# A change to a kernel

A Trainium2 kernel in Tile for eight cores. Each change is traced through the code before it is run; then its result is given, and at the end why.

## The inputs

From the reference program:

~~~python
kernel_name = 'mk_perceiver_d1_seqx_r2_522e7c'
~~~

The reference program's inputs, by name, type and shape, before any split over the cores:

~~~text
x: bfloat16 [1, 256, 512]
ctx_1024: bfloat16 [1, 25088, 512]
L0_xattn_Wq: bfloat16 [512, 512]
L0_xattn_Wk: bfloat16 [512, 512]
L0_xattn_Wv: bfloat16 [512, 512]
L0_xattn_gq: bfloat16 [32]
L0_xattn_bq: bfloat16 [32]
L0_xattn_gk: bfloat16 [32]
L0_xattn_bk: bfloat16 [32]
L0_xattn_Wp: bfloat16 [512, 512]
L0_xattn_bp: bfloat16 [512]
L0_attn_qkv_w: bfloat16 [512, 1536]
L0_attn_qkv_b: bfloat16 [1536]
L0_attn_out_w: bfloat16 [512, 512]
L0_attn_out_b: bfloat16 [512]
L0_ffn_ln_g: bfloat16 [512]
L0_ffn_ln_b: bfloat16 [512]
L0_ffn_router_w: bfloat16 [512, 8]
L0_ffn_up_W: bfloat16 [8, 512, 2048]
L0_ffn_up_b: bfloat16 [8, 2048]
L0_ffn_down_W: bfloat16 [8, 2048, 512]
L0_ffn_down_b: bfloat16 [8, 512]
L0_ffn_spec0_W: bfloat16 [2, 2048, 2048]
L0_ffn_spec0_b: bfloat16 [2, 2048]
L0_ffn_ln0_g: bfloat16 [2, 2048]
L0_ffn_ln0_b: bfloat16 [2, 2048]
L0_ffn_spec1a_W: bfloat16 [2, 2048, 1024]
L0_ffn_spec1a_b: bfloat16 [2, 1024]
L0_ffn_spec1b_W: bfloat16 [2, 1024, 2048]
L0_ffn_spec1b_b: bfloat16 [2, 2048]
L0_ffn_ln1_g: bfloat16 [2, 2048]
L0_ffn_ln1_b: bfloat16 [2, 2048]
L0_ffn_spec2_W: bfloat16 [2, 2048, 2048]
L0_ffn_spec2_b: bfloat16 [2, 2048]
~~~

## The kernel

This version passes the check below. Parts that the changes do not touch are left out, as marked.

~~~python
from contextlib import ExitStack
import ml_dtypes
import numpy as np
import concourse.bass as bass
from concourse import mybir
BF = mybir.dt.bfloat16
F32 = mybir.dt.float32
I32 = mybir.dt.int32
ACT = mybir.ActivationFunctionType
OP = mybir.AluOpType
ALL = ("core_a", "core_b", "hbm")
GRP = [list(range(8))]
AX = mybir.AxisListType.X
def input_shard_spec():
    p = "L0_ffn_"
    s = {"ctx_1024": (None, ALL, None)}
    s[p + "up_W"] = (None, None, ALL)
    s[p + "up_b"] = (None, ALL)
    s[p + "down_W"] = (None, ALL, None)
    for n in ("spec0_W", "spec1a_W", "spec1b_W", "spec2_W"):
        s[p + n] = (None, None, ALL)
    for n in ("spec0_b", "ln0_g", "ln0_b", "spec1a_b", "spec1b_b", "ln1_g", "ln1_b", "spec2_b"):
        s[p + n] = (None, ALL)
    return s
def kernel(tc, ins, outs):
    nc = tc.nc
    V, S, P, G, D = nc.vector, nc.scalar, nc.tensor, nc.gpsimd, nc.sync
# ... lines 28 to 35 left out
    tri = np.tile((np.arange(32)[:, None] <= np.arange(32)[None, :]).astype(np.float32), (4, 1))
    msk = np.broadcast_to((np.arange(8)[None, :] < np.arange(8)[:, None]).astype(np.float32)[:, None, :], (8, 128, 8)).copy()
    cst = np.concatenate([np.eye(128, dtype=np.float32), cen, tri], 1).astype(ml_dtypes.bfloat16)
    cst_d = nc.inline_tensor(cst, name="cst_c")
# ... lines 40 to 42 left out
    with es:
        W = es.enter_context(tc.sbuf_pool(name="persist", bufs=1))
        def T(shape, dt=BF, name=None):
            return W.tile(shape, dt, name=name)
        def rsqrt(pool, xin, yout, shape, iters, tag, flat=False):
            y = pool.tile(shape, F32, name=tag + "_y", tag=tag + "_y")
            t = pool.tile(shape, F32, name=tag + "_t", tag=tag + "_t")
            fl = (lambda a: a.rearrange("p a b -> p (a b)")) if flat else (lambda a: a)
            xin, yout, y, t = fl(xin), fl(yout), fl(y[:]), fl(t[:])
            V.tensor_scalar(y.bitcast(I32), xin.bitcast(I32), -0.5, float(0x5F3759DF), OP.mult, OP.add)
            for i in range(iters):
                V.scalar_tensor_tensor(t, y, -0.5, y, OP.mult, OP.mult)
                V.tensor_mul(t, t, xin)
                V.scalar_tensor_tensor(yout if i == iters - 1 else y, t, 1.5, y, OP.add, OP.mult)
        wpT = T([128, 4, 512], name="wpT")
        warm = T([128, 512], name="warm")
# ... lines 59 to 75 left out
        ones5 = T([128, 128], name="ones5")
        mw = {n: T([128, 8 if n in ("up", "down") else 2, k, w], name=n) for n, k, w in
              (("up", 4, 256), ("spec1a", 16, 128), ("spec0", 16, 256), ("spec1b", 8, 256), ("spec2", 16, 256), ("down", 2, 512))}
        R = {}
        es.enter_context(tc.manual_schedule(engines={mybir.EngineType.PE, mybir.EngineType.DVE, mybir.EngineType.Pool,
                                                     mybir.EngineType.Activation, mybir.EngineType.SP}))
        st1 = ExitStack()
        A = st1.enter_context(tc.sbuf_pool(name="s1", bufs=1))
        wkv = A.tile([128, 4, 2, 512], BF, name="wkv")
        qT = [A.tile([128, 2, 256], BF, name="qT%d" % j) for j in range(2)]
        PS = st1.enter_context(tc.psum_pool(name="ps1", bufs=1))
        mtn = iter(range(1000))
        def mt(bank, dt=F32, name="mt"):
            return PS.tile([128, 512] if dt == F32 else [128, 4, 128], dt, name="%s%d" % (name, mtn.__next__()), offset=2048 * bank)
        a0 = ExitStack()
        A0 = a0.enter_context(tc.sbuf_pool(name="s0", bufs=1))
        xn_ = A0.tile([128, 2, 512], BF, name="xnat")
        wk_n = [A0.tile([128, 2, 512], BF, name="wk_n"), mw["down"][:, 0]]
        wq_n = [A0.tile([128, 2, 512], BF, name="wq_n"), mw["down"][:, 1]]
        gr = A0.tile([4, 4, 32], BF, name="gr")
        rows = A.tile([80, 128], BF, name="rows")
        cT = [A.tile([128, 4, 512], BF, name="cT%d" % c, tag="cT%d" % c) for c in range(6)]
        cTs = A.tile([128, 4, 128], BF, name="cTs")
# ... lines 99 to 103 left out
        def load_chunk(c):
            D.dma_start_transpose(out=cT[c][:], in_=ctx[0, 512 * c:512 * c + 512])
        D.dma_start(out=xn_[:], in_=x[0].rearrange("(t p) c -> p t c", p=128))
        S.dma_start(out=cstt[:], in_=cst_d[:])
        def load_qk(j):
            for t, n in ((wq_n, "Wq"), (wk_n, "Wk")):
                D.dma_start(out=t[j] if j else t[j][:], in_=xa(n)[256 * j:256 * j + 256].rearrange("(o p) c -> p o c", p=128))
        def load_v(j):
            D.dma_start_transpose(out=wkv[:, :, j, 256:], in_=xa("Wv")[j * 256:j * 256 + 256])
# ... lines 113 to 125 left out
        wqT = A.tile([128, 4, 512], BF, name="wqT")
        xlT = A.tile([128, 4, 256], BF, name="xlT")
        def prep_w(nat, dst, bank, j, k, evac):
            ps = mt(bank)
            for c in range(2):
                for o in range(2):
                    P.matmul(ps[:, c * 256 + o * 128:c * 256 + o * 128 + 128], lhsT=nat[j][:, o, (2 * k + c) * 128:(2 * k + c) * 128 + 128],
                             rhs=cent, start=c == 0 and o == 0, stop=True, skip_group_check=True)
            evac(dst[:, 2 * k:2 * k + 2], ps[:].rearrange("p (c n) -> p c n", c=2))
        def wq_dst(j):
            return wqT[:, :, 256 * j:256 * j + 256]
        def wk_dst(j):
            return wkv[:, :, j, :256]
        xst = A0.tile([128, 2, 6], F32, name="xst")
        xmv = A0.tile([128, 2, 2], F32, name="xmv")
        xln = A0.tile([128, 2, 512], BF, name="xln")
# ... lines 142 to 147 left out
        ps = [mt(4 + t, BF) for t in range(2)]
# ... lines 149 to 152 left out
        for k in range(2):
            prep_w(wq_n, wq_dst(0), k, 0, k, S.copy)
        for i in range(1):
            P.matmul(wps[:], lhsT=warm[:, :128], rhs=warm[:], start=True, stop=True)
        ss4 = A0.tile([128, 3, 16], F32, name="ss4")
        sq4 = A0.tile([128, 3, 512], BF, name="sq4")
        r4 = A0.tile([128, 3, 16], F32, name="r4")
        n4 = [(A if i == 2 else A0).tile([128, 512], BF, name="n4_%d" % i) for i in range(3)]
        def cTile(u):
            p, t = divmod(u, 25)
            return cTs[:] if t == 24 else cT[t // 4][:, :, (t % 4) * 128:(t % 4) * 128 + 128]
        def kv_mm(ps, u):
            for c in range(4):
                for g in range(4):
                    P.matmul(ps[32 * g:32 * g + 32], lhsT=cTile(u)[:, c, 32 * g:32 * g + 32], rhs=wkv[:, c, u // 25],
                             start=c == 0, stop=c == 3, tile_position=(0, 32 * g), skip_group_check=True)
        def q_mm(ps, j):
            for t in range(2):
                for c in range(4):
                    P.matmul(ps[:, t * 256:t * 256 + 256], lhsT=xlT[:, c, t * 128:t * 128 + 128], rhs=wqT[:, c, 256 * j:256 * j + 256],
                             start=c == 0 and t == 0, stop=c == 3, skip_group_check=True)
        def half_mm(ps, a, o):
            for u in (a, a + 1):
                for c in range(4):
                    P.matmul(ps[:, (u - a) * 256:(u - a) * 256 + 256], lhsT=cTile(u)[:, c], rhs=wkv[:, c, 0, o:o + 256],
                             start=c == 0 and u == a, stop=c == 3, skip_group_check=True)
        kvt = {}
        def kv_tile(a):
            kvt[a] = A.tile([128, 2, 512], BF, name="kv%d" % a, tag="kv", bufs=8)
            return kvt[a]
        kh_t = {}
        def khtile(a):
            kh_t[a] = A.tile([128, 4, 128], BF, name="kh%d" % a, tag="kh", bufs=5)
            return kh_t[a]
        h32 = lambda a: a.rearrange("p (h d) -> p h d", d=32)
        prep_w(wk_n, wk_dst(0), 6, 0, 0, V.tensor_copy)
        prep_w(wk_n, wk_dst(0), 2, 0, 1, S.copy)
        gps = mt(7, BF, "gps")
        P.transpose(gps[:, 0, :4], gr[:].rearrange("a b d -> a (b d)"), ident[:4, :4])
# ... lines 192 to 194 left out
        xve = A.tile([128, 2], F32, name="xve")
# ... lines 196 to 202 left out
        def kv_step(u, bank=7, e=None):
            if u % 2 == 0:
                kv_tile(u)
            ps = mt(bank)
            kv_mm(ps, u)
            (e or V.tensor_copy)(kvt[u - u % 2][:, u % 2], ps[:])
        def red4(i):
            V.tensor_reduce(out=ss4[:, i], in_=sq4[:, i].rearrange("p (h d) -> p h d", d=32), axis=AX, op=OP.add)
        def newton(x_, y_, u_, o_):
            ops = [lambda: V.tensor_scalar(y_.bitcast(I32), x_.bitcast(I32), -0.5, float(0x5F3759DF), OP.mult, OP.add)]
            for i in range(2):
                ops += [lambda: V.scalar_tensor_tensor(u_, y_, -0.5, y_, OP.mult, OP.mult),
                        lambda: V.tensor_mul(u_, u_, x_),
                        lambda i=i: V.scalar_tensor_tensor(o_ if i else y_, u_, 1.5, y_, OP.add, OP.mult)]
            return ops
        def mul4(i, t):
            c = slice(256 * t, 256 * t + 256)
            V.tensor_tensor(out=h32(n4[i][:, c]), in0=h32(p4[i][:, c]), in1=r4[:, i, 8 * t:8 * t + 8].unsqueeze(2).to_broadcast([128, 8, 32]), op=OP.mult)
        def tr4(i, bank):
            ps = mt(bank, BF)
            for j in range(4):
                P.transpose(ps[:, j], n4[i][:, j * 128:j * 128 + 128], ident)
            return ps
        fl = lambda a: a.rearrange("p a b -> p (a b)")
        red4(0)
        for t in range(2):
            S.activation(r4[:, 0, 8 * t:8 * t + 8], ss4[:, 0, 8 * t:8 * t + 8], ACT.Abs_reciprocal_sqrt, bias=xve[:, t:t + 1], scale=1 / 32)
        red4(1)
        S.activation(r4[:, 1], ss4[:, 1], ACT.Abs_reciprocal_sqrt, bias=eps[:, 0:1], scale=1 / 32)
        S.activation(sq4[:, 2], p4[2][:], ACT.Square)
        S.activation(dum[:], r4[0:1, 1, 0:1], ACT.Sigmoid)
        pv0 = mt(5)
        half_mm(pv0, 0, 256)
        for t in range(2):
            mul4(0, t)
        ps = tr4(0, 3)
        S.activation(qT[0][:].rearrange("p j (t q) -> p t j q", t=2), ps[:].rearrange("p (t j) q -> p t j q", t=2), ACT.Identity,
                     bias=gqs[:, 1:2], scale=gqs[:, 0:1])
        for t in range(2):
            mul4(1, t)
        ps = tr4(1, 2)
        red4(2)
        V.tensor_scalar(khtile(0)[:], ps[:], gk, bk, OP.mult, OP.add)
        S.copy(kv_tile(0)[:, :, 256:], pv0[:].rearrange("p (u n) -> p u n", u=2))
        kv_tile(2)
        kv_step(4, 7, S.copy)
        V.tensor_scalar(ss4[:, 2], ss4[:, 2], 1 / 32, 1e-5, OP.mult, OP.add)
        y4, u4 = [A0.tile([128, 16], F32, name=n) for n in ("y4", "u4")]
        for o in newton(ss4[:, 2], y4[:], u4[:], r4[:, 2]):
            o()
        kv_step(5, 6)
        for t in range(2):
            mul4(2, t)
        a0.close()
        A1 = st1.enter_context(tc.sbuf_pool(name="s1b", bufs=1, reuse_waits="tile"))
        sq_t, ss_t, rs_t, kr_t = {}, {}, {}, {}
        def k_sq(a, e=None):
            sq_t[a] = A1.tile([128, 2, 256], BF, name="sq%d" % a, tag="sq", bufs=2)
            (e or G.tensor_mul)(sq_t[a][:], kvt[a][:, :, :256], kvt[a][:, :, :256])
        def k_red(a):
            s_ = a // 4
            if a % 4 == 0:
                ss_t[s_] = A1.tile([128, 3, 16], F32, name="ss%d" % s_, tag="ss", bufs=2)
                if a == 48:
                    V.memset(ss_t[s_][:], 32.0)
            V.tensor_reduce(out=ss_t[s_][:, (a // 2) % 2], in_=sq_t[a][:].rearrange("p u (h d) -> p (u h) d", d=32), axis=AX, op=OP.add)
        def newton_ops(s_):
            rs_t[s_] = A1.tile([128, 3, 16], BF, name="rs%d" % s_, tag="rs", bufs=3)
            y = A1.tile([128, 48], F32, name="ny", tag="ny", bufs=2)
            w = A1.tile([128, 48], F32, name="nu", tag="nu", bufs=2)
            n = 2
            x_ = fl(ss_t[s_][:, :2])
            return [lambda: V.tensor_scalar(x_, x_, 1 / 32, 1e-5, OP.mult, OP.add)] + newton(
                fl(ss_t[s_][:, :n]), y[:, :16 * n], w[:, :16 * n], fl(rs_t[s_][:, :n]))
        def norm(src, r, name, dma=True, eng=G):
            kn = A1.tile([128, 2, 256], BF, name="kn" + name, tag="kn", bufs=3)
            r = r[:].rearrange("p (u h) -> p u h", u=2)
            for u in range(2):
                eng.tensor_tensor(out=h32(kn[:, u]), in0=h32(src[:, u, :256]), in1=r[:, u].unsqueeze(2).to_broadcast([128, 8, 32]), op=OP.mult)
            if not dma:
                return kn
            kr = A1.tile([128, 4, 128], BF, name="kr" + name, tag="kr", bufs=3)
            D.dma_start_transpose(out=kr[:], in_=kn[:].rearrange("p u n -> p (u n)"))
            return kr
        def k_norm(a, eng=G):
            kr_t[a] = norm(kvt[a], rs_t[a // 4][:, (a // 2) % 2], str(a), a != 4, eng)
        def k_pe(a, bank):
            ps = mt(bank, BF)
            for j in range(4):
                P.transpose(ps[:, j], kr_t[a][:, j // 2, (j % 2) * 128:(j % 2) * 128 + 128], ident)
            kr_t[a] = ps
        def k_fin(a):
            V.tensor_scalar(khtile(a)[:], kr_t[a][:], gk, bk, OP.mult, OP.add)
        ats, ot = {}, {}
        xi = [0]
        def s_row(u):
            kh = kh_t[u - u % 2]
            X = []
            for _ in range(2):
                X.append(PS.tile([128, 2, 512], F32, name="sp%d" % xi[0], offset=4096 * (xi[0] % 3)))
                xi[0] += 1
            for jj in range(2):
                for g in range(4):
                    r = slice(32 * g, 32 * g + 32)
                    P.matmul(X[g // 2][:, g % 2, jj * 256:jj * 256 + 256], lhsT=kh[r, 2 * (u % 2) + jj], rhs=qT[u // 25][r, jj],
                             start=True, stop=True, tile_position=(32 * g, 0))
            if u in (4, 5):
                at = ats[u] = mw["spec2"][:, u - 4, :8].rearrange("p (k a) n -> p k (a n)", a=2)
            else:
                at = ats[u] = A1.tile([128, 4, 512], BF, name="at%d" % u, tag="at", bufs=6)
            for i in range(2):
                S.activation(at[:, 2 * i:2 * i + 2], X[i][:], ACT.Sigmoid)
        def av(u):
            jp, t = divmod(u, 25)
            if t == 0:
                ot[jp] = PS.tile([128, 2, 256], F32, name="OT%d" % jp, offset=6 * 2048)
            vv = kvt[u - u % 2]
            for jj, g in [(jj, 2 * gg + g) for gg in range(2) for jj in range(2) for g in range(2)] if u == 49 else [(jj, g) for jj in range(2) for g in range(4)]:
                P.matmul(ot[jp][32 * g:32 * g + 32, jj], lhsT=vv[:, u % 2, 256 + (4 * jj + g) * 32:256 + (4 * jj + g) * 32 + 32],
                         rhs=ats[u][:, g, jj * 256:jj * 256 + 256], start=t == 0 and jj == 0, stop=t == 24,
                         tile_position=(0, 32 * g), skip_group_check=True)
            if t == 24:
                (S.copy if jp else V.tensor_copy)(osb[:, :, 2 * jp:2 * jp + 2].rearrange("p s j q -> p j s q"), ot[jp][:].rearrange("p j (s q) -> p j s q", s=8))
        def load_rest():
            n = 0
            yield lambda: D.dma_start(out=xown[:], in_=x[0, bass.ds(pid * 32, 32), :])
            for key, ap in (("bp", xa("bp").rearrange("(a p) -> a p", p=128)),
                            ("ob", la("out_b").rearrange("(a p) -> a p", p=128)),
                            ("lng", f("ln_g").rearrange("(a p) -> a p", p=128)),
                            ("lnb", f("ln_b").rearrange("(a p) -> a p", p=128)),
                            *[(k, f(k).rearrange("e (i p) -> (e i) p", p=128)) for k in
                              ("up_b", "spec0_b", "ln0_g", "ln0_b", "spec1a_b", "spec1b_b", "ln1_g", "ln1_b", "spec2_b")]):
                m = ap.shape[0]
                yield lambda n=n, m=m, ap=ap: D.dma_start(out=rows[n:n + m], in_=ap)
                R[key] = n
                n += m
            R["n"] = n
            yield lambda: D.dma_start(out=mask[:], in_=msk_d[bass.ds(pid, 1)].rearrange("a p r -> (a p) r"))
            yield lambda: D.dma_start(out=idf[:], in_=idf_d[:])
            yield lambda: D.dma_start(out=rw[:], in_=f("router_w").rearrange("(c p) e -> p c e", p=128))
        def load_big():
            for h in range(2):
                yield lambda h=h: D.dma_start_transpose(out=wpT[:, :, 256 * h:256 * h + 256], in_=xa("Wp")[256 * h:256 * h + 256])
            for h in range(4):
                yield lambda h=h: D.dma_start(out=qkvw[:, h], in_=la("qkv_w")[128 * h:128 * h + 128])
            for j in range(4):
                yield lambda j=j: D.dma_start(out=outw[32 * j:32 * j + 32], in_=la("out_w")[128 * j:128 * j + 128].rearrange("(g d) n -> d g n", g=4))
            for e in (1, 5, 0, 4, 2, 6, 3, 7):
                yield lambda e=e: D.dma_start(out=mw["up"][:, e], in_=f("up_W")[e].rearrange("(c p) n -> p c n", p=128))
            for n, h in (("spec1a", 2), ("spec0", 4), ("spec1b", 2), ("spec2", 4)):
                k = mw[n].shape[2] // h
                for e in range(2):
                    for i in range(h):
                        yield lambda n=n, e=e, i=i, k=k: D.dma_start(out=mw[n][:, e, i * k:i * k + k], in_=f(n + "_W")[e, i * k * 128:(i + 1) * k * 128].rearrange("(k p) n -> p k n", p=128))
            for e in (3, 7, 2, 0, 4, 6, 1, 5):
                yield lambda e=e: D.dma_start(out=mw["down"][:, e], in_=f("down_W")[e].rearrange("(i p) n -> p i n", p=128))
        loads, bigs = list(load_rest()), list(load_big())
        def next_load(q):
            if q:
                q.pop(0)()
        load_chunk(3)
        for o in loads:
            o()
        qk1 = A.tile([128, 2, 256], BF, name="qk1")
        nops = {}
        def newt(s_, i, j):
            if s_ not in nops:
                nops[s_] = newton_ops(s_)
            for o in nops[s_][i:j]:
                o()
        def early(h):
            m = h % 4
            if m == 3 and 7 <= h < 49:
                k_fin(h + 1)
            elif m == 0 and 8 <= h < 48:
                k_fin(h + 2)
            elif h == 5:
                k_fin(6)
            if h == 24:
                V.tensor_scalar(qT[1][:].rearrange("p j (t q) -> p t j q", t=2), R["q1"][:].rearrange("p (t j) q -> p t j q", t=2),
                                gqs[:, 0:1], gqs[:, 1:2], OP.mult, OP.add)
        def late(h):
            m, s_ = h % 4, h // 4 + 1
            if h == 1:
                newt(1, 0, 4)
            elif m == 2 and 2 < h < 44:
                k_red(h + 6)
            elif m == 3 and s_ <= 11:
                if 3 < h < 43:
                    k_red(h + 7)
                if h > 3:
                    newt(s_ + 1, 0, 3)
            elif m == 0 and 4 <= h <= 44:
                newt(s_, 3, 8)
                k_norm(4 * s_)
                if 4 * s_ + 2 < 50:
                    k_norm(4 * s_ + 2)
            elif h == 9:
                G.tensor_mul(sqq, qk1[:], qk1[:])
            elif h == 13:
                V.tensor_reduce(out=ssq[:], in_=sqq.rearrange("p u (h d) -> p (u h) d", d=32), axis=AX, op=OP.add)
                for t in range(2):
                    V.tensor_scalar(ssq[:, 8 * t:8 * t + 8], ssq[:, 8 * t:8 * t + 8], 1 / 32, xve[:, t:t + 1], OP.mult, OP.add)
            elif h in (17, 21):
                for o in nq1[:4] if h == 17 else nq1[4:]:
                    o()
                if h == 21:
                    R["q1"] = norm(qk1, rsq, "q1")
        sqq = mw["spec2"][:, 0, 8:10]
        ssq, yq, uq = [A.tile([128, 16], F32, name=n) for n in ("ssq", "yq", "uq")]
        rsq = A.tile([128, 16], BF, name="rsq")
        nq1 = newton(ssq[:], yq[:], uq[:], rsq[:])
        rsum = W.tile([128, 2, 4], F32, name="rsum")
        rmean = W.tile([128, 2, 4], BF, name="rmean")
        xTc = W.tile([128, 4, 32], F32, name="xTc")
        obc = W.tile([128, 4], F32, name="obc")
        mx = W.tile([128, 32], F32, name="mx")
        def centre_weights(k, w):
            for c in range(4):
                yield lambda c=c: V.tensor_reduce(out=rsum[:, k, c:c + 1], in_=w[:, c], axis=AX, op=OP.add)
            yield lambda: V.tensor_scalar(rsum[:, k], rsum[:, k], 1 / 512, None, OP.mult)
            yield lambda: V.tensor_copy(rmean[:, k], rsum[:, k])
            for c in range(4):
                yield lambda c=c: V.tensor_scalar(w[:, c], w[:, c], rsum[:, k, c:c + 1], None, OP.subtract)
        def col(k, i=0, m=1):
            return cols[:, R[k] + i:R[k] + i + m]
        def own_rows():
            n = R["n"]
            ps = mt(7, BF, "rowps")
            P.transpose(ps[:, 0, :n], rows[:n], ident[:n, :n])
            V.tensor_copy(cols[:, :n], ps[:, 0, :n])
        def own_x():
            ps = mt(7, BF, "xops")
            for c in range(4):
                P.transpose(ps[:, c, :32], xown[:, c * 128:c * 128 + 128], ident[:32, :32])
            V.tensor_tensor(out=xTp[:], in0=ps[:, :, :32], in1=col("bp", 0, 4).unsqueeze(2).to_broadcast([128, 4, 32]), op=OP.add)
            V.tensor_copy(xb[:, :4], xTp[:])
            V.tensor_copy(xb[:, 4, :4], col("ob", 0, 4))
        def own_mean():
            ps = mt(7, F32, "xmean")
            for c in range(4):
                P.matmul(ps[:, :32], lhsT=ones5[:], rhs=xb[:, c], start=c == 0, stop=c == 3)
            for c in range(4):
                P.matmul(ps[:, 32:33], lhsT=ones5[:], rhs=xb[:, 4, c:c + 1], start=False, stop=c == 3, skip_group_check=True)
            V.tensor_copy(mo[:], ps[:, 32:33])
            V.tensor_tensor(out=xTc[:], in0=xTp[:], in1=ps[:, :32].unsqueeze(1).to_broadcast([128, 4, 32]), op=OP.subtract)
            V.tensor_scalar(mx[:], ps[:, :32], mo[:], None, OP.add)
            V.tensor_scalar(obc[:], col("ob", 0, 4), mo[:], None, OP.subtract)
        xb = A.tile([128, 5, 32], BF, name="xb")
        mo = A.tile([128, 1], F32, name="mo")
        prep = [o for k, w in enumerate((wpT, outw)) for o in centre_weights(k, w)]
        for h in range(50):
            if h not in (5, 6, 7):
                s_row(h)
            for a in {7: (0, 1), 8: (2, 3), 9: (4,), 46: (41, 42), 47: (43, 44), 48: (45, 46), 49: (47,)}.get(h, (h - 5,) if h >= 10 else ()):
                av(a)
            early(h)
            u = h + 9
            if h == 0:
                kv_step(6)
                k_sq(4)
                ps = tr4(2, 6)
                V.tensor_scalar(khtile(2)[:], ps[:], gk, bk, OP.mult, OP.add)
                k_red(4)
            elif h == 1:
                kv_step(7)
                k_sq(6, V.tensor_mul)
                kv_step(8, 6, S.copy)
                k_red(6)
            elif h == 2:
                kv_step(9)
                prep_w(wk_n, wk_dst(1), 6, 1, 0, S.copy)
                newt(1, 4, 8)
                k_norm(4, V)
                k_norm(6)
                k_sq(8, V.tensor_mul)
            elif h == 3:
                kv_tile(10)
                ps = mt(7)
                kv_mm(ps, 10)
                prep_w(wk_n, wk_dst(1), 6, 1, 1, S.copy)
                k_pe(4, 5)
                k_fin(4)
                V.tensor_copy(kvt[10][:, 0], ps[:])
                k_red(8)
            elif h == 4:
                kv_step(11)
                s_row(5)
                ps = mt(6)
                half_mm(ps, 2, 256)
                k_sq(10, V.tensor_mul)
                k_red(10)
                newt(2, 0, 3)
                V.tensor_copy(kvt[2][:, :, 256:], ps[:].rearrange("p (u n) -> p u n", u=2))
                kv_step(12)
            elif h == 5:
                s_row(6)
                kv_step(13)
                prep_w(wq_n, wq_dst(1), 6, 1, 0, V.tensor_copy)
                k_sq(12)
                kv_step(14)
                prep_w(wq_n, wq_dst(1), 6, 1, 1, S.copy)
            elif h == 6:
                s_row(7)
                kv_step(15)
                ps = mt(6)
                q_mm(ps, 1)
                S.copy(qk1[:].rearrange("p t n -> p (t n)"), ps[:])
                k_sq(14)
            elif u < 50:
                kv_step(u)
                if u % 2 or u == 49:
                    k_sq(u - 1)
            late(h)
            if h == 5:
                load_v(1)
            if h in (3, 6):
                load_chunk(4 + h // 6)
            if h == 9:
                D.dma_start_transpose(out=cTs[:, :, :64], in_=ctx[0, 3072:3136])
            if h >= 5 and h not in (6, 9):
                for _ in range(2 if h > 42 else (1, 2, 1, 1)[h % 4] if h > 15 else (0, 2, 1, 1)[h % 4]):
                    next_load(bigs)
            if h > 41:
                if h < 45:
                    (own_rows, own_x, own_mean)[h - 42]()
                else:
                    for _ in range(5):
                        if prep:
                            prep.pop(0)()
        while bigs:
            next_load(bigs)
        for u in (48, 49):
            av(u)
        st1.close()
        def bcast(pairs, kind):
            with tc.collective(replica_groups=GRP, shared_outs=[d for d, _, _ in pairs], sems=1) as cc:
                (r,) = cc.sems
                tot = 0
                for d, s, pat in pairs:
                    kw = dict(sizes=pat[1]) if pat[1] else {}
                    kw[kind] = pat[0]
                    tot += cc.remote_dma_broadcast_einops(d, s, remote_sem=r, **kw)
                cc.wait_inc(r, tot, acquire=[d for d, _, _ in pairs])
        AG = ("R p f -> S p R f", None)
        A2A = ("R p S f -> S p R f", None)
        W2 = es.enter_context(tc.sbuf_pool(name="late", bufs=1, reuse_waits="tile"))
        dnb = W2.tile([8, 512], BF, name="dnb")
        D.dma_start(out=dnb[:], in_=f("down_b")[:])
        PX = es.enter_context(tc.psum_pool(name="ps2", bufs=1, reuse_waits="tile"))
        C = es.enter_context(tc.sbuf_pool(name="s2r", bufs=1, reuse_waits="tile"))
        s2 = ExitStack()
        B = s2.enter_context(tc.sbuf_pool(name="s2", bufs=1, reuse_waits="tile"))
        qb = B.tile([1, 1536], BF, name="qb")
        D.dma_start(out=qb[:], in_=la("qkv_b").rearrange("(a c) -> a c", a=1))
        pn = iter(range(1000))
        def pt(name, bank, shape=(128, 4, 32), dt=F32):
            return PX.tile(list(shape), dt, name="%s_%d" % (name, next(pn)), offset=2048 * bank)
        def dummies(n, bank=7):
            ps = pt("wps", bank, (128, 512))
            for _ in range(n):
                P.matmul(ps[:], lhsT=warm[:, :128], rhs=warm[:], start=True, stop=True)
        bcast([(oall[:], osb[:].rearrange("p s j q -> p s (j q)"), A2A)], "rearrange")
        dummies(4)
        ps = pt("osum", 0)
        for r in range(8):
            P.matmul(ps[:].rearrange("p j q -> p (j q)"), lhsT=ident, rhs=oall[:, r], start=r == 0, stop=r == 7)
        oT = B.tile([128, 4, 32], BF, name="oT")
        V.tensor_copy(oT[:], ps[:])
        def proj(w, n, src, name, off=0, bank=2):
            ps = pt(name, bank, (128, n, 32))
            for o in range(n):
                for c in range(4):
                    P.matmul(ps[:, o], lhsT=w[:, c, off + o * 128:off + o * 128 + 128], rhs=src[:, c],
                             start=o == 0 and c == 0, stop=c == 3, skip_group_check=True)
            return ps
        def bc4(a):
            return a.unsqueeze(1).to_broadcast([128, 4, 32])
        def cb(k, i=0, m=4):
            return col(k, i, m).unsqueeze(2).to_broadcast([128, m, 32])
        def variance(d, name):
            q = B.tile([128, 4, 32], BF, name=name + "q")
            V.tensor_mul(q[:], d[:], d[:])
            ps = pt(name + "v", 1, (128, 32))
            for c in range(4):
                P.matmul(ps[:], lhsT=ones5[:], rhs=q[:, c], start=c == 0, stop=c == 3)
            return ps
        def mean_of(k, src):
            ps = pt("pm", 0, (128, 32))
            for c in range(4):
                P.matmul(ps[:], lhsT=rmean[:, k, c:c + 1].to_broadcast([128, 128]), rhs=src[:, c], start=c == 0, stop=c == 3)
            return ps
        ps = proj(wpT, 4, oT, "wp")
        pm1 = mean_of(0, oT)
        d1 = B.tile([128, 4, 32], F32, name="d1")
        V.tensor_tensor(out=d1[:], in0=ps[:], in1=xTc[:], op=OP.add)
        v1 = variance(d1, "l1")
        r1 = B.tile([128, 32], F32, name="r1")
        S.activation(r1[:], v1[:], ACT.Abs_reciprocal_sqrt, bias=eps[:, 0:1])
        mt1 = C.tile([128, 32], F32, name="mt1")
        V.tensor_tensor(out=mt1[:], in0=pm1[:], in1=mx[:], op=OP.add)
        pk = [pt("pk", b, (128, 128)) for b in (2, 0)]
        pv, pq = pt("pv", 3, (128, 128)), pt("pq", 1)
        def tok_bias(ps, off):
            for j in range(4):
                P.matmul(ps[32 * j:32 * j + 32], lhsT=ones[:1, :32], rhs=qb[:, off + j * 128:off + j * 128 + 128], start=True, stop=False,
                         tile_position=(0, 32 * j), skip_group_check=True)
        def tok_proj(ps, off):
            for c in range(4):
                for j in range(4):
                    P.matmul(ps[32 * j:32 * j + 32], lhsT=xl[:, c], rhs=qkvw[:, c, off + j * 128:off + j * 128 + 128], start=False, stop=c == 3,
                             tile_position=(0, 32 * j), skip_group_check=True)
        def feat_proj(ps, off):
            for j in range(4):
                P.matmul(ps[:, j], lhsT=qb[:, off + j * 128:off + j * 128 + 128], rhs=ones[:1, :32], start=j == 0, stop=False, skip_group_check=True)
            for j in range(4):
                for c in range(4):
                    P.matmul(ps[:, j], lhsT=qkvw[:, c, off + j * 128:off + j * 128 + 128], rhs=xl[:, c], start=False, stop=c == 3, skip_group_check=True)
        for ps, off in ((pk[0], 512), (pk[1], 512), (pv, 1024)):
            tok_bias(ps, off)
        xl = B.tile([128, 4, 32], BF, name="xl")
        V.tensor_tensor(out=xl[:], in0=d1[:], in1=bc4(r1[:]), op=OP.mult)
        d1o = C.tile([128, 4, 32], F32, name="d1o")
        G.tensor_tensor(out=d1o[:], in0=d1[:], in1=obc[:].unsqueeze(2).to_broadcast([128, 4, 32]), op=OP.add)
        va = B.tile([128, 4, 33], BF, name="va")
        G.memset(va[:, :, 32:], 1.0)
        def elu1(pe, pr, name):
            f = (lambda a: a) if len(pe.shape) == 2 else (lambda a: a.rearrange("p a b -> p (a b)"))
            ze = B.tile([128, 128], F32, name="ze" + name)
            zr = B.tile([128, 128], F32, name="zr" + name)
            o = B.tile([128, 128], BF, name="e" + name)
            S.activation(ze[:], f(pe[:]), ACT.Exp)
            V.tensor_scalar(zr[:], f(pr[:]), 0.0, None, OP.max)
            V.scalar_tensor_tensor(o[:], ze[:], 1.0, zr[:], OP.min, OP.add)
            return o
# ... lines 638 to 640 left out
        tok_proj(pv, 1024)
        S.copy(va[:, :, :32], pv[:].rearrange("p (g d) -> p g d", d=32))
        sp = pt("st", 4, (128, 4, 512))
        for i in range(4):
# ... lines 645 to 648 left out
        ks = B.tile([128, 4, 33], BF, name="ks")
        V.tensor_copy(ks[:], sp[:, :, :33])
        kva = B.tile([128, 8, 4, 33], BF, name="kva")
# ... lines 652 to 657 left out
        qm = [B.tile([128, 4, 128], BF, name="qm%d" % i) for i in range(2)]
# ... lines 659 to 667 left out
        scs = B.tile([128, 4, 32], BF, name="scs")
        V.tensor_tensor(out=scs[:], in0=dg[:, :, :32], in1=trit.unsqueeze(1).to_broadcast([128, 4, 32]), op=OP.mult)
# ... lines 670 to 681 left out
        ads = B.tile([128, 4, 33], F32, name="ads")
        V.tensor_copy(ads[:], ad[:])
        V.tensor_scalar(ads[:, :, 32:], ads[:, :, 32:], 1e-6, None, OP.add)
        at_ = B.tile([128, 4, 33], F32, name="at_")
        V.tensor_tensor(out=at_[:], in0=av_[:, :, :33], in1=ads[:], op=OP.add)
        nr = B.tile([128, 4, 1], F32, name="nr")
        V.reciprocal(nr[:], at_[:, :, 32:])
        ao = B.tile([128, 4, 32], BF, name="ao")
        V.tensor_tensor(out=ao[:], in0=at_[:, :, :32], in1=nr[:].to_broadcast([128, 4, 32]), op=OP.mult)
        aT = B.tile([128, 4, 32], BF, name="aT")
        V.transpose(aT[:].rearrange("p j q -> p (j q)"), ao[:].rearrange("p j q -> p (j q)"))
        ps = proj(outw, 4, aT, "ow")
        pm2 = mean_of(1, aT)
        d2 = C.tile([128, 4, 32], F32, name="d2")
        V.tensor_tensor(out=d2[:], in0=ps[:], in1=d1o[:], op=OP.add)
        v2 = variance(d2, "l2")
        d2g = B.tile([128, 4, 32], F32, name="d2g")
        V.tensor_tensor(out=d2g[:], in0=d2[:], in1=cb("lng"), op=OP.mult)
        dummies(4, 3)
        r2 = C.tile([128, 2, 32], F32, name="r2")
# ... lines 702 to 704 left out
        nxf = B.tile([128, 4, 32], F32, name="nxf")
        V.tensor_tensor(out=nxf[:], in0=d2g[:], in1=bc4(r2[:, 0]), op=OP.mult)
        nx = C.tile([128, 4, 32], BF, name="nx")
        V.tensor_tensor(out=nx[:], in0=nxf[:], in1=cb("lnb"), op=OP.add)
        nxa = W2.tile([128, 8, 4, 32], BF, name="nxa")
        bcast([(nxa[:].rearrange("p r j q -> p r (j q)"), nx[:].rearrange("p j q -> p (j q)"), AG)], "repeat")
        hid = C.tile([128, 4, 32], F32, name="hid")
        xh = C.tile([128, 4, 32], F32, name="xh")
        G.tensor_tensor(out=hid[:], in0=d2[:], in1=bc4(r2[:, 1]), op=OP.mult)
        V.tensor_tensor(out=mt1[:], in0=mt1[:], in1=pm2[:], op=OP.add)
# ... lines 715 to 720 left out
        lgs = C.tile([32, 8], F32, name="lgs")
        V.tensor_copy(lgs[:], lg[:])
        m8 = C.tile([32, 8], F32, name="m8")
        V.max(out=m8[:], in_=lgs[:])
        mid = C.tile([32, 1], F32, name="mid")
        V.tensor_tensor(out=mid[:], in0=m8[:, 0:1], in1=m8[:, 1:2], op=OP.add)
        wm = C.tile([32, 8], F32, name="wm")
        V.tensor_scalar(wm[:], lgs[:], m8[:, 1:2], None, OP.is_ge)
        V.tensor_scalar(mid[:], mid[:], -0.5, None, OP.mult)
        ld = C.tile([32, 8], F32, name="ld")
        S.activation(ld[:], lgs[:], ACT.Tanh, bias=mid[:])
        V.tensor_scalar(ld[:], ld[:], 0.5, 0.5, OP.mult, OP.add)
        wt = C.tile([32, 8], BF, name="wt")
        V.tensor_tensor(out=wt[:], in0=wm[:], in1=ld[:], op=OP.mult)
        wb = C.tile([128, 256], BF, name="wb")
        wB = W2.tile([128, 8, 8, 32], BF, name="wB")
        wT = W2.tile([8, 32], BF, name="wT")
        xhT = W2.tile([128, 128], F32, name="xhT")
        yall = [W2.tile([128, 8, 64], BF, name="yall%d" % h) for h in range(2)]
        fa = [W2.tile([128, 8, 128], BF, name="fa%d" % h) for h in range(2)]
        def spread_weights():
            ps = pt("wb", 1, (128, 8, 32))
            for e in range(8):
                P.matmul(ps[:, e], lhsT=wt[:, e:e + 1].to_broadcast([32, 128]), rhs=ident[:32, :32], start=True, stop=True,
                         skip_group_check=True)
            V.tensor_copy(wb[:], ps[:].rearrange("p e q -> p (e q)"))
            ps = pt("wtp", 0, (8, 32), BF)
            P.transpose(ps[:], wt[:], ident[:32, :32])
            V.tensor_copy(wT[:], ps[:])
        def residual():
            ps = pt("xht", 3, (128, 128))
            for c in range(4):
                P.matmul(ps[32 * c:32 * c + 32], lhsT=xh[:, c], rhs=idf[:], start=True, stop=True, tile_position=(0, 32 * c),
                         skip_group_check=True)
            V.tensor_copy(xhT[:], ps[:])
        s2.close()
        B = es.enter_context(tc.sbuf_pool(name="s3", bufs=1, reuse_waits="tile"))
        yp = [pt("yp", 4 + h, (128, 2, 256)) for h in range(2)]
        rot = {"z": [(6, 7, 2), 0], "m": [(0, 1), 0]}
        def fz(name, shape=(128, 2, 256), tag="z"):
            r = rot[tag]
            r[1] += 1
            return pt(name, r[0][r[1] % len(r[0])], shape)
        Hs = {e: B.tile([128, 8, 2, 256], BF, name="H%d" % e) for e in (1, 5, 0, 4, 2, 6)}
        T1 = {e: B.tile([128, 8, 256], BF, name="T1_%d" % e) for e in (1, 5)}
        SA = {p: B.tile([128, 8, 8], F32, name="SA%d" % p) for p in (0, 1)}
# ... lines 767 to 775 left out
        def send(k, src, kw={"repeat": AG[0]}):
            inc = cc.remote_dma_broadcast_einops(dst[k], src, remote_sem=sem[k], **kw)
            cc.wait_inc(sem[k], inc, acquire=[dst[k]])
        h1, hw_ = {}, {}
        def up(e):
            ps = fz("up")
            for i in range(2):
                for c in range(4):
                    P.matmul(ps[:, i], lhsT=mw["up"][:, e, c, i * 128:i * 128 + 128], rhs=nxa[:, :, c, :],
                             start=i == 0 and c == 0, stop=c == 3, skip_group_check=True)
            h1[e] = B.tile([128, 2, 256], BF, name="h1_%d" % e, **(dict(tag="h2", bufs=3) if e in (3, 7) else dict(tag="h1", bufs=4)))
            for i in range(2):
                S.activation(h1[e][:, i], ps[:, i], ACT.Gelu, bias=col("up_b", 2 * e + i))
        def weigh(e, h2, eng=V):
            hw_[e] = B.tile([128, 2, 256], BF, name="hw%d" % e, tag="hw", bufs=4)
            for i in range(2):
                eng.tensor_tensor(out=hw_[e][:, i].rearrange("p (r q) -> p r q", r=8), in0=h2[:, i].rearrange("p (r q) -> p r q", r=8),
                                in1=wB[:, :, e], op=OP.mult)
        ydone = [0]
        def down(e, halves=(0, 1)):
            ydone[0] += 1
            for o in [2 * h + k for h in halves for k in range(2)]:
                for i in range(2):
                    P.matmul(yp[o // 2][:, o % 2], lhsT=mw["down"][:, e, i, o * 128:o * 128 + 128], rhs=hw_[e][:, i],
                             start=ydone[0] == 1 and i == 0 and o % 2 == 0, stop=ydone[0] >= 9 and i == 1, skip_group_check=True)
        def spec(w, src, nk, mid=lambda: None):
            ps = fz("sp")
            for i in range(2):
                for k in range(nk):
                    P.matmul(ps[:, i], lhsT=w[:, k, i * 128:i * 128 + 128], rhs=src(k), start=i == 0 and k == 0, stop=k == nk - 1,
                             skip_group_check=True)
                if i == 0:
                    mid()
            return ps
        zz = {}
        on2 = B.tile([128, 1], BF, name="on2")
        G.memset(on2[:], 1 / 2048)
        st = {p: B.tile([128, 2, 4], F32, name="st%d" % p) for p in (0, 1)}
        def z_evac(e, ps, b):
            z = zz[e] = B.tile([128, 2, 256], BF, name="zz%d" % e, tag="zz", bufs=4)
            q = B.tile([128, 2, 256], BF, name="zq%d" % e, tag="zq", bufs=2)
            for i in range(2):
                S.activation(z[:, i], ps[:, i], ACT.Identity, bias=col(*b(i)))
            V.tensor_mul(q[:], z[:], z[:])
            return z, q
        def stats(zq, p, n):
            ps = fz("st", (128, 2, 2), tag="m")
            for k in range(2):
                for t in range(2):
                    for i in range(2):
                        P.matmul(ps[:, k, t:t + 1], lhsT=zq[k][:, i, t * 128:t * 128 + 128], rhs=on2[:],
                                 start=t == 0 and k == 0 and i == 0, stop=i == 1, skip_group_check=True)
            S.copy(st[p][:, n], ps[:].rearrange("p k t -> p (k t)"))
        def ln_coef(p):
            r = B.tile([128, 8], F32, name="r%d" % p)
            vr = B.tile([128, 4], F32, name="vr%d" % p)
            ab = B.tile([128, 2, 4], F32, name="ab%d" % p)
            y = B.tile([128, 4], F32, name="ly%d" % p)
            u = B.tile([128, 4], F32, name="lu%d" % p)
            hl = B.tile([128, 2, 8], BF, name="hl%d" % p)
# ... lines 836 to 847 left out
        def ln_bcast(hl, n):
            ps = fz("lb", (128, 2, 2, 128), tag="m")
            for k in range(2):
                for t in range(2):
                    for v in range(2):
                        i = k * 4 + n * 2 + t
                        P.matmul(ps[:, k, t], lhsT=hl[:, v, i:i + 1].to_broadcast([128, 128]), rhs=ident,
                                 start=k == 0 and t == 0 and v == 0, stop=v == 1, skip_group_check=True)
            return ps
        def ln_apply(e, ps, ops=()):
            zh = B.tile([128, 2, 256], BF, name="zh%d" % e, tag="zh", bufs=2)
            tm = B.tile([128, 2, 256], F32, name="tm%d" % e, tag="tm", bufs=2)
            bb = lambda k: ps[:, k].rearrange("p t q -> p (t q)")
            ops = list(ops)
            for k in range(4):
                i = k % 2
                if k < 2:
                    V.tensor_tensor(out=tm[:, i], in0=zz[e][:, i], in1=bb(0), op=OP.mult)
                else:
                    V.tensor_tensor(out=zh[:, i], in0=tm[:, i], in1=bb(1), op=OP.subtract)
                for o in ops[k:k + 1] if k < 3 else ops[3:]:
                    o()
            return zh
        def h2_tile(e):
            return B.tile([128, 2, 256], BF, name="h2_%d" % e, tag="h2", bufs=3)
        fl3 = lambda a: a[:].rearrange("p i q -> p (i q)")
        H_ = lambda e: (lambda k: Hs[e][:, k // 2, k % 2])
        t1 = {}
        def s1a(n, e):
            ps = fz("s1a", (128, 256))
            for k in range(16):
                P.matmul(ps[:], lhsT=mw["spec1a"][:, n, k], rhs=Hs[e][:, k // 2, k % 2], start=k == 0, stop=k == 15)
            t1[e] = B.tile([128, 256], BF, name="t1_%d" % e)
            S.activation(t1[e][:], ps[:], ACT.Gelu, bias=col("spec1a_b", n))
            send(("T", e), t1[e][:])
        def act2(e, ps, b, g=None, eng=V):
            h = h2_tile(e)
            for i in range(2):
                S.activation(h[:, i], ps[:, i], ACT.Gelu, bias=col(*b(i)), scale=col(*g(i)) if g else 1.0)
            weigh(e, h, eng)
        up(1)
        send(("H", 1), fl3(h1[1]))
# ... lines 890 to 907 left out
        send(("H", 6), fl3(h1[6]))
        down(3)
        down(7)
        z0 = z_evac(0, spec(mw["spec0"][:, 0], H_(0), 16), lambda i: ("spec0_b", i))
        p4_ = spec(mw["spec0"][:, 1], H_(4), 16, lambda: stats(z0, 0, 0))
        z4 = z_evac(4, p4_, lambda i: ("spec0_b", 2 + i))
        p1_ = spec(mw["spec1b"][:, 0], lambda k: T1[1][:, k], 8)
        stats(z4, 0, 1)
        send(("S", 0), st[0][:].rearrange("p n k -> p (n k)"))
        z1 = z_evac(1, p1_, lambda i: ("spec1b_b", i))
        p5_ = spec(mw["spec1b"][:, 1], lambda k: T1[5][:, k], 8)
        stats(z1, 1, 0)
        z5 = z_evac(5, p5_, lambda i: ("spec1b_b", 2 + i))
# ... lines 921 to 924 left out
        def mid5():
            stats(z5, 1, 1)
            send(("S", 1), st[1][:].rearrange("p n k -> p (n k)"))
        p2_ = spec(mw["spec2"][:, 0], H_(2), 16, mid5)
        act2(2, p2_, lambda i: ("spec2_b", i), eng=G)
        lb = {0: ln_bcast(hl0, 0), 4: ln_bcast(hl0, 1)}
        p6_ = spec(mw["spec2"][:, 1], H_(6), 16)
        for n, e in enumerate((0, 4)):
            zh = ln_apply(e, lb[e], c1[:7] if n == 0 else c1[7:])
            act2(e, zh, lambda i: ("ln0_b", 2 * n + i), lambda i: ("ln0_g", 2 * n + i))
        act2(6, p6_, lambda i: ("spec2_b", 2 + i))
        lb = {1: ln_bcast(hl1, 0), 5: ln_bcast(hl1, 1)}
        for e in (2, 0, 4, 6):
            down(e)
        for n, e in enumerate((1, 5)):
            zh = ln_apply(e, lb[e])
# ... lines 941 to 948 left out
        ysb = [B.tile([128, 2, 256], BF, name="ysb%d" % h, tag="zq", bufs=2) for h in range(2)]
        down(1)
        ydone[0] = 8
        for h in range(2):
            down(5, (h,))
            S.copy(ysb[h][:].rearrange("p a b -> p (a b)").rearrange("p (s j q) -> p j s q", s=8, j=2), yp[h][:].rearrange("p j (s q) -> p j s q", s=8))
            send(("y", h), ysb[h][:].rearrange("p a b -> p (a b)").rearrange("p (s f) -> p s f", s=8), {"rearrange": A2A[0]})
        dummies(2, 3)
        fo = [B.tile([128, 128], BF, name="fo%d" % h) for h in range(2)]
# ... lines 958 to 966 left out
        for o in range(4):
            (D if o % 2 else S).dma_start(out=od[o], in_=fa[o // 2][32 * o:32 * o + 32])
        ces.close()
~~~

## The check

Each version is built for the chip and then run in the instruction-level simulator with its race detector on. The run must end, and the outputs must be finite and agree with the reference within bounds. A version can fail by a data race, a semaphore race, a deadlock, NaN or inf, wrong values, a read of memory that it has not written, or a refusal by the build. The simulator fills memory that was never written with NaN and refuses most reads of bytes that still belong to an earlier tile. Tile gives a tile its slot at its first write; tiles of one tag take their slots in the order in which the code first writes them, while other ready work may be reordered; a deadlock over slots is found when the kernel is built.

## Change 1, to the kernel above

~~~diff
--- before.py
+++ after.py
@@ -285,7 +285,7 @@
             D.dma_start_transpose(out=kr[:], in_=kn[:].rearrange("p u n -> p (u n)"))
             return kr
         def k_norm(a, eng=G):
-            kr_t[a] = norm(kvt[a], rs_t[a // 4][:, (a // 2) % 2], str(a), a != 4, eng)
+            kr_t[a] = norm(kvt[a], rs_t[a // 4][:, (a // 2) % 2], str(a), a not in (4, 8), eng)
         def k_pe(a, bank):
             ps = mt(bank, BF)
             for j in range(4):
@@ -306,8 +306,8 @@
                     r = slice(32 * g, 32 * g + 32)
                     P.matmul(X[g // 2][:, g % 2, jj * 256:jj * 256 + 256], lhsT=kh[r, 2 * (u % 2) + jj], rhs=qT[u // 25][r, jj],
                              start=True, stop=True, tile_position=(32 * g, 0))
-            if u in (4, 5):
-                at = ats[u] = mw["spec2"][:, u - 4, :8].rearrange("p (k a) n -> p k (a n)", a=2)
+            if 4 <= u < 8:
+                at = ats[u] = mw["spec2"][:, u % 2, 8 * (u // 6):8 * (u // 6) + 8].rearrange("p (k a) n -> p k (a n)", a=2)
             else:
                 at = ats[u] = A1.tile([128, 4, 512], BF, name="at%d" % u, tag="at", bufs=6)
             for i in range(2):
@@ -372,13 +372,9 @@
                 o()
         def early(h):
             m = h % 4
-            if m == 3 and 7 <= h < 49:
-                k_fin(h + 1)
-            elif m == 0 and 8 <= h < 48:
+            if m == 0 and 8 <= h < 48:
                 k_fin(h + 2)
-            elif h == 5:
-                k_fin(6)
-            if h == 24:
+            if h == 23:
                 V.tensor_scalar(qT[1][:].rearrange("p j (t q) -> p t j q", t=2), R["q1"][:].rearrange("p (t j) q -> p t j q", t=2),
                                 gqs[:, 0:1], gqs[:, 1:2], OP.mult, OP.add)
         def late(h):
@@ -387,12 +383,16 @@
                 newt(1, 0, 4)
             elif m == 2 and 2 < h < 44:
                 k_red(h + 6)
+                if h > 6:
+                    k_fin(h + 2)
+            elif h == 46:
+                k_fin(48)
             elif m == 3 and s_ <= 11:
                 if 3 < h < 43:
                     k_red(h + 7)
                 if h > 3:
                     newt(s_ + 1, 0, 3)
-            elif m == 0 and 4 <= h <= 44:
+            elif m == 0 and 8 <= h <= 44:
                 newt(s_, 3, 8)
                 k_norm(4 * s_)
                 if 4 * s_ + 2 < 50:
@@ -408,7 +408,7 @@
                     o()
                 if h == 21:
                     R["q1"] = norm(qk1, rsq, "q1")
-        sqq = mw["spec2"][:, 0, 8:10]
+        sqq = mw["down"][:, 2, 0].rearrange("p (u n) -> p u n", u=2)
         ssq, yq, uq = [A.tile([128, 16], F32, name=n) for n in ("ssq", "yq", "uq")]
         rsq = A.tile([128, 16], BF, name="rsq")
         nq1 = newton(ssq[:], yq[:], uq[:], rsq[:])
@@ -452,10 +452,12 @@
         mo = A.tile([128, 1], F32, name="mo")
         prep = [o for k, w in enumerate((wpT, outw)) for o in centre_weights(k, w)]
         for h in range(50):
-            if h not in (5, 6, 7):
+            if h < 5:
                 s_row(h)
-            for a in {7: (0, 1), 8: (2, 3), 9: (4,), 46: (41, 42), 47: (43, 44), 48: (45, 46), 49: (47,)}.get(h, (h - 5,) if h >= 10 else ()):
+            for a in {7: (0, 1), 8: (2, 3), 9: (4,), 45: (40, 41), 46: (42, 43), 47: (44, 45), 48: (46,), 49: (47,)}.get(h, (h - 5,) if h >= 10 else ()):
                 av(a)
+            if 8 <= h < 49:
+                s_row(h + 1)
             early(h)
             u = h + 9
             if h == 0:
@@ -490,25 +492,32 @@
                 s_row(5)
                 ps = mt(6)
                 half_mm(ps, 2, 256)
+                S.copy(kvt[2][:, :, 256:], ps[:].rearrange("p (u n) -> p u n", u=2))
                 k_sq(10, V.tensor_mul)
                 k_red(10)
-                newt(2, 0, 3)
-                V.tensor_copy(kvt[2][:, :, 256:], ps[:].rearrange("p (u n) -> p u n", u=2))
+                k_fin(6)
+                newt(2, 0, 4)
                 kv_step(12)
+                newt(2, 4, 8)
+                k_norm(8, V)
+                k_norm(10)
             elif h == 5:
                 s_row(6)
                 kv_step(13)
+                k_pe(8, 3)
+                k_fin(8)
+                k_sq(12)
                 prep_w(wq_n, wq_dst(1), 6, 1, 0, V.tensor_copy)
-                k_sq(12)
+                s_row(7)
                 kv_step(14)
-                prep_w(wq_n, wq_dst(1), 6, 1, 1, S.copy)
+                prep_w(wq_n, wq_dst(1), 6, 1, 1, V.tensor_copy)
             elif h == 6:
-                s_row(7)
                 kv_step(15)
+                k_sq(14)
+                s_row(8)
                 ps = mt(6)
                 q_mm(ps, 1)
                 S.copy(qk1[:].rearrange("p t n -> p (t n)"), ps[:])
-                k_sq(14)
             elif u < 50:
                 kv_step(u)
                 if u % 2 or u == 49:
~~~

### Trace

1. Hunks in order.
 - `k_norm`: block 8 joins block 4 in skipping the DMA transpose (`kr` tag loses a tile).
 - `s_row`: rows 4 to 7 put `ats` in `mw["spec2"]`; rows 6 and 7 leave the `at` tag (bufs=6).
 - `early`/`late`: `k_fin` of the multiples of 4 from 12 on moves to `late`, `k_fin(6)` leaves, the `qT[1]` write moves from 24 to 23, and the `m == 0` branch starts at 8.
 - `sqq`: moves to `mw["down"][:, 2, 0]`.
 - Main loop: `s_row(h + 1)` for 8 <= h < 49, and a new `av` table for 45 to 49.
 - Steps 4 to 6: `kvt[2]` copy to ScalarE, newton of set 2, both norms, `k_pe(8, 3)` on PSUM bank 3, and moved `s_row` calls and evacuations.

2. Block 8. In step 4, `k_red(10)` comes before `newt(2, 0, 4)`, and `k_red(8)` was in step 3, so both halves of `ss_t[2]` are written. `newton_ops` returns 1 + 7 = 8 operations; slices 0:4 and 4:8 run each once. Does `late(4)` repeat them? `m == 0 and 8 <= h <= 44` is false at 4, and `late(7)` has s_ = 2 and calls `newt(3, 0, 3)`. Nothing runs twice.
 `k_norm(8, V)` gives `a not in (4, 8)` false, so `norm` returns `kn`, shape [128, 2, 256]. `k_pe` slices `[:, j // 2, (j % 2) * 128:...]`, which fits, and sets `kr_t[8]` to the PSUM tile that `k_fin(8)` reads on VectorE. VectorE may read bf16 from PSUM, and there is only one tensor input there.

3. Bank 3 for `k_pe(8, 3)`. X tiles cycle over bank pairs (0,1), (2,3), (4,5), two per row. Row 6 takes xi 12 and 13: pairs 0 and 1. So bank 3 belongs to row 6's second X tile when `k_pe(8, 3)` is issued. Is that a wait that can close a cycle? The transposes wait for row 6's second Sigmoid on ScalarE. That Sigmoid follows the `kvt[2]` copy in step 4, which needs only the earlier `half_mm`. Neither needs later TensorE work.
 Row 7 takes xi 14, 15: pairs 2 and 0. Row 8 takes xi 16, 17: pairs 1 and 2; its first matmul waits for `k_fin(8)`, issued earlier on VectorE, which waits only for the transposes. The chain is acyclic, and Tile orders the overlapping PSUM tiles, so no two engines meet in that bank.

4. Which rows run? Rows 0 to 4 come from `h < 5`, row 5 from step 4, rows 6 and 7 from step 5, row 8 from step 6, and rows 9 to 49 from `s_row(h + 1)` at 8 to 48. Each once, in ascending order.
 `kh` before each row: `k_fin(6)` in step 4 before row 6; `k_fin(8)` in step 5 before row 8 in step 6; `k_fin(10)` in `early(8)` before row 10 in step 9; `k_fin(12)` in `late(10)` before row 12 in step 11. Middle: `k_fin(28)` in `late(26)`, row 28 in step 27. Last: `k_fin(46)` in `early(44)`, row 46 in step 45; `k_fin(48)`, row 48 in step 47. At 46 the branch `m == 2 and 2 < h < 44` is false, so control does reach `elif h == 46`. At 42, `k_fin(44)` runs before row 44 in step 43.

5. Are the transposed keys there that early? `k_norm(12)` and `k_norm(14)` stand in `late(8)`, finished in `late(10)` and `early(12)`. `k_norm(48)` stands in `late(44)`, after `k_red(48)` in `late(42)` and newton in `late(43)` and `late(44)`. Each `k_fin` has an earlier producer.
 `kr` (bufs=3) now runs 6, 10, 12, 14, 16, 18, ... Tile 14 takes 6's slot, read in step 4; 16 takes 10's, read in `early(8)` before `late(12)`. Around q1: 20, 22, 24, 26, q1, 28, 30. Tile 26 in `late(20)` takes 20's (read in `late(18)`), q1 takes 22's (read in `early(20)`), 28 takes 24's (`late(22)`), 30 takes q1's (`early(23)`). Every release is issued before its reuse.
 `kn` (bufs=3): 4, 6, 8, 10, 12, 14. Tile 10 reuses 4, read by `k_pe(4, 5)` in step 3; 14 reuses 8, read by `k_pe(8, 3)`.

6. `kh` (bufs=5): 0, 2, 4, 6, 8, then 10 over 0 in `early(8)`; rows 0 and 1 are long issued. Tile 12 over 2, likewise; 18 over 8 in `early(16)`, after rows 8 and 9. No wait points forward.

7. `at` (bufs=6) holds 0, 1, 2, 3, 8, 9, then row 10 over 0, 11 over 1, 12 over 2, 13 over 3, and from 14 row u over u - 6. Row 14 is in step 13 and needs `av(8)`, which step 13 issues as `h - 5 = 8`, ahead of `s_row(14)`. Exactly tight, so is the tail in order? Row 46 in step 45 needs `av(40)`, first there; row 47 in step 46 needs 41, in step 45; row 48 needs 42, row 49 needs 43, both in step 46. The `av` table gives 40, 41 / 42, 43 / 44, 45 / 46 / 47, then 48, 49 after the loop: all once, and `av(46)` in step 48 follows row 46 in step 45.

8. `spec2` views. Row 4: [0, 0:8]; row 5: [1, 0:8]; row 6: 6 // 6 = 1, [0, 8:16]; row 7: [1, 8:16]. Each is 8 x 256 = 4 x 512 elements and disjoint. The old `sqq` at [0, 8:10] would overlap row 6, and it has moved. New `sqq` is [128, 2, 256] from 512 columns, written by GpSimd at 9 and read at 13. Could a weight load land on it between? `down` loads start at position 42 of `bigs` (2 + 4 + 4 + 8 + 24); by step 13 only about 7 have been issued. `spec2` loads start at position 34, well after `av(7)` in step 12. `wk_n[1]` and `wq_n[1]` use experts 0 and 1 of `down`, not 2. Some setup lines are left out, so another early use of expert 2 is not visible.

9. `qT[1]`. Row 25 now runs in step 24, so the write must come sooner: `if h == 23` does that, after `s_row(24)`, which still reads `qT[0]` (24 // 25 = 0). `R["q1"]` is set in `late(21)`. The order holds.

10. `kv` tag (bufs=8). First writes run 0, 4, 6, 8, 10, 2, 12, 14; the ScalarE copy of `kvt[2]` remains after tile 10's and before `kv_step(12)`. Should slots go in that rotation, `kvt[18]` in step 9 would wait for `av(5)` in step 10. `av(5)` is first on TensorE there and needs only row 5's scores and V data already made, so VectorE resumes. Likewise `kvt[24]` in step 15 over 10 would need `av(11)` in step 16; ahead of it `s_row(16)` needs `k_fin(16)` from `late(14)`, already past on VectorE. Stalls, not cycles.
 `sq` (bufs=2): 12 over 8, reduced in step 3; 14 over 10, reduced in step 4; 16 in step 8 over 12, reduced in `late(6)`.

11. Remaining step 5 and 6 moves. Bank 6: `half_mm`, both `prep_w` and `q_mm` follow each other, each evacuated by an instruction issued before the next; `OT0` starts in step 7. `prep_w` reads `wq_n[1]` into `wqT` before `q_mm`. `k_sq(12)` follows `kv_step(13)` and `k_sq(14)` follows `kv_step(15)`, so both halves exist. GpSimd touches only SBUF.

12. Weighing. All producers precede their readers, slot reuse is at worst tight, and no wait points to an instruction blocked behind it. The riskiest new access is bank 3 in `k_pe(8, 3)`, closed by row 6's Sigmoid being issued earlier and `k_fin(8)` standing before row 8. Residual doubt is the unseen setup use of `down`. The forecast is that the check will be passed.

Verdict before the run: it passes the check (chance of passing: 88 in 100).

### Result

The version passed the check.

## Why change 1 passed

A near version read memory that it had not written, or went out of bounds:

~~~text
concourse.bass_interp.WorkerFailure: Worker process crashed during simulation: 1 (exit code 1), 2 (exit code 1), 3 (exit code 1), 4 (exit code 1), 5 (exit code 1), 6 (exit code 1), 7 (exit code 1), 8 (exit code 1)
Worker 1 raised RuntimeError: Attempt to read data for sbuf tensor qT1_131 (id: 33) accessed memory that's uninitialized
(The other workers' errors are in this exception's `raised`, and on stderr.)
~~~

From that version to this one:

~~~diff
--- before.py
+++ after.py
@@ -375,5 +375,5 @@
             if m == 0 and 8 <= h < 48:
                 k_fin(h + 2)
-            if h == 24:
+            if h == 23:
                 V.tensor_scalar(qT[1][:].rearrange("p j (t q) -> p t j q", t=2), R["q1"][:].rearrange("p (t j) q -> p t j q", t=2),
                                 gqs[:, 0:1], gqs[:, 1:2], OP.mult, OP.add)
~~~

The change makes score rows 9 to 49 run one step earlier: the main loop now issues `s_row(h + 1)` for 8 <= h < 49. Row 25 is the first to read the second query tile, since `rhs=qT[u // 25][r, jj]` gives index 1 at u = 25, and it is now issued at h = 24.

In that iteration `s_row(h + 1)` stands before `early(h)`. A write of `qT[1]` in `early(24)` would therefore be traced after the matmuls that read it. The dependency Tile records follows the order in which the code issues accesses, so nothing would make the read wait for a later write.

The line that keeps this right is `if h == 23:`. It puts the `V.tensor_scalar(qT[1][:]...` write one iteration before row 25. Its source is ready: `R["q1"] = norm(qk1, rsq, "q1")` is set in `late(21)`.

The near version differs only in `if h == 24:`. Its message names `qT1_131` as uninitialized, the tile built with `name="qT%d" % j` for j = 1. The message does not name the reader; in the printed code only `s_row` reads `qT[1]`, for u >= 25, and row 25 is the first of these. In the kernel before the change, row 25 was issued at h = 25, so a write at h = 24 came first.

The trace in hindsight. The forecast was right. Step 9 decided it: it puts row 25 in step 24, requires the earlier write and finds `R["q1"]` set in `late(21)`. Step 12 ranks bank 3 as the riskiest access, whereas the near version's run showed that the `qT[1]` timing is a place that breaks if the write comes one step later.

Step 10 reasons from a supposed rotation ("Should slots go in that rotation"), a guess. Step 8 leaves early use of `down` expert 2 to left-out lines. The pass shows that neither doubt led to a failure in the build or in the simulator; behaviour on a chip is not run.

To carry over. When a software-pipelined loop issues a consumer one iteration earlier, find the first trip at which its index switches to another buffer, and check that this buffer's write is still issued before that read, including the order of calls within one iteration.
